# Cross-attention with quantised queries and keys, then a routed low-rank feed-forward

A Trainium2 kernel in raw Bass, and a series of changes to it. Each change is traced through the code, then its result is given.

The kernel programs each engine's queue directly and orders the queues by counting semaphores. A preparation loop projects queries, keys and values, quantises queries and keys through rings of three buffers, and stores the results in DRAM. The main loop runs over 16 heads, four query blocks and three bodies of 15 groups of four key tiles. In it the tensor engine writes scores into three PSUM banks, the scalar engine exponentiates them into the ring `y`, the Pool engine scales `y` into `xh`, and the tensor engine accumulates sums and weighted values in bank 7, while the vector engine finds score maxima for the following head. Once the last head is done, the engines compute the output projection, the routing and the feed-forward part.

## The inputs

The reference program's inputs, by name, type and shape:

~~~text
x: float32 [16, 100, 256]
ctx_2048: float32 [16, 1444, 256]
L0_xattn_Wq: float32 [256, 256]
L0_xattn_bq: float32 [256]
L0_xattn_Wkv: float32 [256, 512]
L0_xattn_bkv: float32 [512]
L0_xattn_Wp: float32 [256, 256]
L0_xattn_bp: float32 [256]
L0_ffn_Wr: float32 [256, 8]
L0_ffn_br: float32 [8]
L0_ffn_W1: float32 [256, 1024]
L0_ffn_b1: float32 [1024]
L0_ffn_W2: float32 [1024, 256]
L0_ffn_b2: float32 [256]
L0_ffn_A1: float32 [8, 16, 256]
L0_ffn_B1: float32 [8, 1024, 16]
L0_ffn_A2: float32 [8, 16, 1024]
L0_ffn_B2: float32 [8, 256, 16]
~~~

## The kernel

This version passes the check below. Parts that the changes do not touch are left out, as marked.

~~~python
from contextlib import ExitStack
import concourse.bass as bass
import numpy as np
from concourse import mybir
F32 = mybir.dt.float32
BF16 = mybir.dt.bfloat16
F16 = mybir.dt.float16
ALU = mybir.AluOpType
ACT = mybir.ActivationFunctionType
AX = mybir.AxisListType
RMAX = bass.bass_isa.ReduceOp.max
ds = bass.ds
P = 128
BATCH, SEQ, D = 16, 100, 256
H, HD = 16, 16
NQ = BATCH * SEQ
NK = 16 * 1444
E, R, FF = 8, 16, 1024
DC = D // P
FC = FF // P
LORA_SCALE = 2.0
EPS = 1e-5
QMAX = 127.0
PMAX = 255.0
SMIN = 1e-8
RNE = 12582912.0
INT_STEP = 2.0 ** -24
QT_TILES = 13
NQP = QT_TILES * P
XTILES = 16
TPS = 4
STEP = TPS * P
Q_STEPS = XTILES // TPS
K_STEPS = NK // STEP
STEPS = Q_STEPS + K_STEPS + 1
RING = 3
LOOP_AT = Q_STEPS + 1
LOOP_N = (STEPS - 1 - RING - LOOP_AT) // RING
BODIES = 12
CHUNKS = 2 * BODIES
CSTEP = 962
CSIZE = NK - (CHUNKS - 1) * CSTEP
CHALF = CSIZE // 2
JOBS = 2 * QT_TILES
BLOCKS, BODY_C = 4, 3
QB = NQ // BLOCKS
GROUPS, GT = 15, 4
BTILES = GROUPS * GT
TILES = BODY_C * BTILES + 1
LASTK = NK - P
DUP = BODY_C * BTILES * P - LASTK
YR = 5
LAG_SUM, LAG_PV = 1, 2
S2_RING = 3
SINGLE = (2, 6, 10, 14)
JOBS_AT = [1 if s in SINGLE else 2 for s in range(GROUPS)]
REGION = BTILES * P
REGIONS = [(0, REGION), (REGION, REGION), (2 * REGION, NK - 2 * REGION)]
KROWS = ((0, 0), (16, 0), (32, 0), (48, 1), (64, 1), (80, 2))
QROWS = ((0, 0), (16, 1), (32, 2), (48, 0), (64, 1), (80, 0))
NROW = 6 * HD
MROW = NROW + 3
SROWS = (0, 16, 32, 64, 80, 96)
HALVES = ((0, 48), (64, 112))
QS_PARTS = ((0, 7), (7, QT_TILES))
VCH = 20
VPARTS = GROUPS // 5
SLOTS_BLOCK = BODY_C * JOBS + 2
SLOTS_HEAD = BLOCKS * SLOTS_BLOCK + 2
assert sum(JOBS_AT) == JOBS and CSIZE % 2 == 0 and DUP == 64
assert Q_STEPS + 1 + RING * LOOP_N <= STEPS - 2
EPI_SLOT = 6
ITEMS = FC * E
BATCH_I = 8
AR, CR = 4, 16
R_STEPS = 8 + 2 * 9 + 1
class Step:
    def __init__(self, first, i=None):
        self.first, self.i = first, i
        self.n = first if i is None else first + RING * i
        self.r = first % RING
    def uses(self, since):
        u = (self.first - since) // RING + 1
        return u if self.i is None else u + self.i
    def __add__(self, k):
        return Step(self.first + k, self.i)
# ... lines 87 to 94 left out
def has(k, first=0):
    return k.i is not None or first <= k.first < STEPS
def build(nc, x, ctx, Wq, bq, Wkv, bkv, Wp, bp, Wr, br, W1, b1, W2, b2, A1, B1, A2, B2, out):
    stack = ExitStack()
    with stack:
        def sem(name):
            return stack.enter_context(nc.semaphore(name))
        def dram(name, shape, dt):
            return nc.dram_tensor(name, shape, dt, kind="Internal").ap()
        def tensors(st):
            return lambda name, shape, dt: st.enter_context(nc.sbuf_tensor(name, shape, dt))
# ... lines 106 to 112 left out
        psum = stack.enter_context(nc.psum_tensor("psum", [P, 8, 512], F32))
# ... lines 114 to 126 left out
        O = sb("O", [SEQ, BLOCKS * H + 1, BLOCKS, HD], F32)
# ... lines 128 to 145 left out
        with ExitStack() as st:
            sb = tensors(st)
            K3 = sb("K3", [P, 2, NK], BF16)
            QT = sb("QT", [P, 3, NQP], BF16)
            QS = sb("QS", [P, NQP], BF16)
# ... lines 151 to 236 left out
        vxw_in = sem("vxw_in")
        main_init, ones_ready, ring_init = sem("main_init"), sem("ones_ready"), sem("ring_init")
        s1_ready, s1_free = sem("s1_ready"), sem("s1_free")
        m_step, m3_ready, mt_copied = sem("m_step"), sem("m3_ready"), sem("mt_copied")
        s2_ready, exp_done = sem("s2_ready"), sem("exp_done")
        summed, summed_x = sem("summed"), sem("summed_x")
        rounded_y, rounded_yx = sem("rounded_y"), sem("rounded_yx")
        table_ready = sem("table_ready")
        pv_done, pv_done_x = sem("pv_done"), sem("pv_done_x")
        evicted, rsum_done = sem("evicted"), sem("rsum_done")
        fw_in, x1_in, out_stored = sem("fw_in"), sem("x1_in"), sem("out_stored")
        b2n_zero, f_const, f_zero = sem("b2n_zero"), sem("f_const"), sem("f_zero")
        w_turned, w_ready, attn_ready = sem("w_turned"), sem("w_ready"), sem("attn_ready")
        o_turned, oT_ready, o_proj, x1_ready = sem("o_turned"), sem("oT_ready"), sem("o_proj"), sem("x1_ready")
        ln2_step, ln2_root, h_turned, hT_ready = sem("ln2_step"), sem("ln2_root"), sem("h_turned"), sem("hT_ready")
        logits, r_step, r_exp, comb_ready = sem("logits"), sem("r_step"), sem("r_exp"), sem("comb_ready")
        comb_turned, combT_ready, comb_spread = sem("comb_turned"), sem("combT_ready"), sem("comb_spread")
# ... lines 254 to 261 left out
        def kv_psum(j):
            return psum[:, 2 + j, :]
        ct_psum, kt_psum = psum[:, 0:2, :], psum[:, 6:8, :]
        def qi_psum(c):
            return psum[:, 2 * c:2 * c + 2, :].rearrange("p a n -> p (a n)").bitcast(BF16)
        def s1_buf(n):
            return psum[:, 2 * (n % 2):2 * (n % 2) + 2, :]
        def s2_bank(j):
            return psum[:, 4 + j % S2_RING, 0:QB]
        ACC = psum[:, 7, 0:QB]
        def block_of(h, b):
            return BLOCKS * h + b
        def groups_before(h, b, c):
            return BODY_C * GROUPS * block_of(h, b) + GROUPS * c
        def tiles_before(h, b, c):
            return TILES * block_of(h, b) + 1 + BTILES * c
        def body_of(h, b, c):
            return BODIES * h + BODY_C * b + c
        PRO_SLOTS = BODIES * JOBS + 2
        def s1_at(h, b, c, pass1):
            if pass1:
                return PRO_SLOTS + SLOTS_HEAD * h + SLOTS_BLOCK * b + JOBS * c
            return PRO_SLOTS + SLOTS_HEAD * (H - 1) + 2 * b
        def bodies(eng, body, head_start=lambda h, pass1: None):
            with eng.Fori(0, H - 1) as h:
                head_start(h, True)
                with eng.Fori(0, BLOCKS) as b:
                    body(h, b, 0, True)
                    with eng.Fori(1, BODY_C) as c:
                        body(h, b, c, True, later=True)
                body(h, None, None, True)
            head_start(H - 1, False)
            with eng.Fori(0, BLOCKS) as b:
                body(H - 1, b, 0, False)
                with eng.Fori(1, BODY_C) as c:
                    body(H - 1, b, c, False, later=True)
        FW = 16 * (10 + E + E * DC)
        T2 = psum[:, 4:6, 0:QB]
        def item(i):
            pair, e, f2 = i // (2 * E), i % (2 * E) // 2, i % 2
            return 2 * pair + f2, e, 2 * (pair % 2) + f2
        def pool_after(pool):
            pool.wait_ge(s1_free, 2 + s1_at(H - 1, BLOCKS, 0, False) + 2)
            pool.memset(b2n[:], 0.0).then_inc(b2n_zero, 1)
            pool.iota(iota_i[:], pattern=[[1, E]], base=0, channel_multiplier=0).then_inc(f_const, 1)
            pool.memset(sel_e[:], 0.0).then_inc(f_zero, 1)
            pool.memset(mask_d[:], 0.0).then_inc(f_zero, 1)
            pool.wait_ge(f_zero, 2)
            pool.affine_select(out=sel_e[:], in_=sel_e[:], compare_op=ALU.not_equal, fill=1.0, base=0,
                               pattern=[[-1, E], [0, P]], channel_multiplier=1).then_inc(f_const, 1)
            seen = 2
            for step, value in ((0, 1.0), (1, -1.0)):
                for r in range(R):
                    m = mask_d[:, step:E]
                    pool.affine_select(out=m, in_=m, compare_op=ALU.not_equal, fill=value, base=-r,
                                       pattern=[[-R, E - step]], channel_multiplier=1).then_inc(f_zero, 1)
                    seen += 1
                    pool.wait_ge(f_zero, seen)
            pool.sem_inc(f_const, 1)
            with pool.Fori(0, BLOCKS) as b:
                for i in range(ITEMS):
                    f, e, _ = item(i)
                    pool.wait_ge(c_made, AR + ITEMS * b + i + 1)
                    if e == 0:
                        if i < 2:
                            pool.wait_ge(block_done, b)
                        pool.sem_inc(pool_passed, 1)
                        pool.tensor_scalar(mix[:, f, :], act_c[:, i % CR, :], 1.0, 0.0, ALU.mult, ALU.add)\
                            .then_inc(mixed, 1)
                    else:
                        pool.wait_ge(mixed, CR + ITEMS * b + i - 1)
                        pool.tensor_tensor(mix[:, f, :], mix[:, f, :], act_c[:, i % CR, :], ALU.add).then_inc(mixed, 1)
        def act_after(act):
# ... lines 335 to 339 left out
            for b in range(BLOCKS):
                act.wait_ge(o_turned, b + 1)
                act.wait_ge(o_proj, b)
                act.activation(oT[:], psum[:, 6:8, 0:QB], ACT.Copy).then_inc(oT_ready, 1)
            act.wait_ge(ln2_step, 7)
            act.activation(st2n[:, 2, :], st2n[:, 1, :], ACT.Sqrt).then_inc(ln2_root, 1)
            for b in range(BLOCKS):
                act.wait_ge(h_turned, b + 1)
                act.activation(hT[:, :, b * QB:(b + 1) * QB], psum[:, 6:8, 0:QB], ACT.Copy).then_inc(hT_ready, 1)
            act.wait_ge(r_step, 3)
            act.activation(lg[:, 1, :, :], lg[:, 0, :, :], ACT.Exp).then_inc(r_exp, 1)
            act.wait_ge(comb_turned, 1)
            act.activation(combT[:].rearrange("p (b n) -> p b n", b=BLOCKS), psum[0:E, 0:4, 0:QB], ACT.Copy)\
                .then_inc(combT_ready, 1)
            with act.Fori(0, BLOCKS) as b:
                for e in range(E):
                    act.wait_ge(comb_spread, E * b + e + 1)
                    if e == 0:
                        act.wait_ge(c_made, AR + ITEMS * b)
                    act.activation(combB[:, e, :], psum[:, e % 4, 0:QB], ACT.Copy).then_inc(combB_ready, 1)
                for i in range(ITEMS):
                    f, e, bank = item(i)
# ... lines 362 to 368 left out
        def dve_after(dve):
            dve.wait_ge(x1_in, 16)
            dve.wait_ge(fw_in, FW)
            rows = O[:, 1:, :, :].rearrange("p (h b) s d -> p (b s) h d", h=H)
            for hh in range(H):
# ... lines 374 to 414 left out
            def per_row(v):
                return v.unsqueeze(2).to_broadcast([SEQ, BATCH, E])
            p, q, s0 = lg[:, 1, :, :], lg[:, 0, :, :], lgs[:, 0, :]
            iota_b = iota_e[:].unsqueeze(1).to_broadcast([SEQ, BATCH, E])
            dve.wait_ge(logits, 1)
            dve.wait_ge(f_const, 3)
            then(dve.tensor_tensor(lg[:, 0, :, :], psum[0:SEQ, 4, 0:BATCH * E].rearrange("p (t e) -> p t e", e=E),
                                   br_r[:].unsqueeze(1).to_broadcast([SEQ, BATCH, E]), ALU.add))
# ... lines 423 to 445 left out
            with dve.Fori(0, BLOCKS) as b:
                dve.wait_ge(combT_ready, 1)
                dve.tensor_copy(combS[:], combT[:, ds(b * QB, QB)]).then_inc(combS_ready, 1)
                dve.wait_ge(t1_ready, b + 1)
                for e in range(E):
# ... lines 451 to 462 left out
                dve.wait_ge(rows_ready, b + 1)
                dve.wait_ge(out_stored, 16 * b)
                dve.tensor_tensor(res[:], psum[0:SEQ, 6:8, :].rearrange("p a (s n) -> p (a s) n", n=D),
                                  x1[:, ds(BLOCKS * b, BLOCKS), :], ALU.add).then_inc(block_done, 1)
        def pe_after(pe):
            pe.wait_ge(fw_in, FW)
            pe.wait_ge(s1_free, 2 + s1_at(H - 1, BLOCKS, 0, False) + 2)
            for c in range(DC):
                last = pe.transpose(psum[:, 0, c * P:(c + 1) * P], a1[:, c * P:(c + 1) * P], identf[:])
# ... lines 472 to 580 left out
        def _(sp):
            sp.dma_start(wkv[:], Wkv.rearrange("(c p) n -> p c n", p=P)).then_inc(weights_in, 16)
            sp.dma_start(wq[:], Wq.rearrange("(c p) n -> p c n", p=P)).then_inc(weights_in, 16)
            sp.dma_start(bkv_r[:], bkv.partition_broadcast(P)).then_inc(weights_in, 16)
            sp.dma_start(bq_r[:], bq.partition_broadcast(P)).then_inc(weights_in, 16)
            full = NQ // P
            sp.dma_start(xn[:, 0:full, :], x_rows[0:full * P, :].rearrange("(t p) d -> p t d", p=P)).then_inc(x_in, 16)
            sp.dma_start(xn[0:NQ - full * P, full, :], x_rows[full * P:NQ, :]).then_inc(x_in, 16)
            def key_row(k):
                if k.i is None and k.first == STEPS - 1:
                    return NK - STEP
                return (k.n - Q_STEPS) * STEP
# ... lines 593 to 625 left out
            def slot(k):
                load(k + RING)
                store_v(k)
                store_k(k + -1)
# ... lines 630 to 636 left out
            def load_region(head, parity, r):
                at, size = REGIONS[r]
                for row, i in KROWS:
                    sp.dma_start(K3[row:row + HD, parity, at:at + size],
                                 kT_d[i, ds(head * HD, HD), at:at + size]).then_inc(k_in[r], 16)
            def load_q(head, ring):
                for row, i in QROWS:
                    sp.dma_start(QT[row:row + HD, ring, :], qT_d[i, ds(head * HD, HD), 0:NQP]).then_inc(q_in, 16)
# ... lines 645 to 649 left out
            def load_k1(head, cp, j):
                for k, (top, end) in enumerate(HALVES):
                    keys = ds((2 * cp + j) * CSTEP + k * CHALF, CHALF)
                    sp.dma_start(K1[top:end, j, 0:CHALF], kT_d[:, ds(head * HD, HD), keys]).then_inc(k1_in[j], 16)
            def after_job(slot):
                sp.wait_ge(s1_ready, slot + 1)
# ... lines 656 to 696 left out
            def next_values(h, b, c, last, head_end):
                carry = 0 if last else (BODY_C * b + c + 1) // BODIES
                base = s1_at(h, b, c, True) + 2
                nxt = BODY_C * b + c + 1
                head = h + 1 + nxt // BODIES
                for q in range(VPARTS):
                    if not last and q == 0:
                        after_job(base + QT_TILES - 1)
                        load_k1(head % H, nxt % BODIES, 0)
                    if not last and q == 1 and head_end:
                        after_job(base + QT_TILES + QS_PARTS[0][1] - 1)
                        load_qs((h + 2) % H, 0)
                    if not last and q == 2:
                        after_job(base + JOBS - 1)
                        load_k1(head % H, nxt % BODIES, 1)
                        if head_end:
                            load_qs((h + 2) % H, 1)
                    sp.wait_ge(pv_done, YR + groups_before(h, b, c) + 5 * (q + 1))
                    sp.dma_start(vwin[:, q, :, :].rearrange("p t d -> p (t d)"),
                                 v_d[ds((h + carry) * 9 + 3 * ((c + 1) % BODY_C) + q, 1), :, :]
                                 .rearrange("a p n -> (a p) n")).then_inc(v_in[q], 16)
            def blocks(h, b, last, refill):
                head = (h if last else h + (b + 1) // BLOCKS)
                for c in range(BODY_C):
                    next_values(h, b, c, last, refill and c == BODY_C - 1)
                    if c == 0:
                        sp.wait_ge(pv_done_x, block_of(h, b) + 1)
                        sp.dma_start(vxw[:], vx_d[ds(head, 1), :, :].rearrange("a p n -> (a p) n"))\
                            .then_inc(vxw_in, 16)
                    if refill:
                        nxt = (h + 2) % H
                        load_region(nxt, h % 2, c)
            with sp.Fori(0, H - 1) as h:
                sp.wait_ge(q_in, 96 * (h + 2))
                load_q((h + 2) % H, (h + 2) % 3)
                with sp.Fori(0, BLOCKS - 1) as b:
                    blocks(h, b, False, False)
                blocks(h, BLOCKS - 1, False, True)
            with sp.Fori(0, BLOCKS) as b:
                blocks(H - 1, b, True, False)
            for j in range(2):
                sp.wait_ge(k1_in[j], 32 * (BODIES * H + 1))
            for piece in range(2):
                sp.wait_ge(qs_in[piece], 96 * (H + 1))
            sp.wait_ge(s1_free, 2 + s1_at(H - 1, BLOCKS, 0, False) + 2)
            sp.dma_start(x1[:], x.rearrange("b s d -> s b d")).then_inc(x1_in, 16)
            sp.dma_start(wp[:], Wp.rearrange("(c p) n -> p c n", p=P)).then_inc(fw_in, 16)
            sp.dma_start(bp_r[:], bp.partition_broadcast(SEQ)).then_inc(fw_in, 16)
            sp.dma_start(wr[:], Wr.rearrange("(c p) n -> p c n", p=P)).then_inc(fw_in, 16)
            sp.dma_start(br_r[:], br.partition_broadcast(SEQ)).then_inc(fw_in, 16)
            sp.dma_start(w1[:], W1.rearrange("(c p) n -> p c n", p=P)).then_inc(fw_in, 16)
            sp.dma_start(w2[:], W2.rearrange("(c p) n -> p c n", p=P)).then_inc(fw_in, 16)
            sp.dma_start(b1c[:], b1.rearrange("(c p) -> p c", p=P), allow_slow_non_contiguous=True).then_inc(fw_in, 16)
            sp.dma_start(b2_r[:], b2.partition_broadcast(E)).then_inc(fw_in, 16)
            sp.dma_start(a1[:], A1.rearrange("e r d -> (e r) d")).then_inc(fw_in, 16)
            sp.dma_start(a2[:], A2.rearrange("e r f -> (e r) f")).then_inc(fw_in, 16)
            sp.wait_ge(b2n_zero, 1)
            for e in range(E):
                sp.dma_start(b1n[:, :, e, :], B1[e].rearrange("(c p) r -> p c r", p=P)).then_inc(fw_in, 16)
            for e in range(E):
                for c in range(DC):
                    sp.dma_start(b2n[:, c, e // 4, e % 4, 0:R], B2[e, c * P:(c + 1) * P, :]).then_inc(fw_in, 16)
            with sp.Fori(0, BLOCKS) as b:
                sp.wait_ge(block_done, b + 1)
                sp.dma_start(out.rearrange("b s d -> s b d")[:, ds(BLOCKS * b, BLOCKS), :], res[:]).then_inc(out_stored, 16)
            sp.wait_ge(out_stored, 16 * BLOCKS)
        @block.gpsimd
        def _(pool):
            pool.memset(identf[:], 0.0).then_inc(zeroed, 1)
            pool.memset(identb[:], 0.0).then_inc(zeroed, 1)
            pool.memset(sel[:], 0.0).then_inc(zeroed, 1)
            for w in (ones, ones_x):
                pool.memset(w[:, 0:HD], 0.0).then_inc(zeroed, 1)
                pool.memset(w[:, HD:HD + 1], INT_STEP).then_inc(zeroed, 1)
            pool.memset(xn[:, QT_TILES:XTILES, :], 0.0).then_inc(zeroed, 1)
            pool.wait_ge(zeroed, 8)
            pool.memset(xn[NQ % P:P, QT_TILES - 1, :], 0.0).then_inc(zeroed, 1)
            pool.wait_ge(zeroed, 9)
            diag = dict(compare_op=ALU.not_equal, fill=1.0, base=0, pattern=[[-1, P]], channel_multiplier=1)
            pool.affine_select(out=identf[:], in_=identf[:], **diag).then_inc(ident_ready, 1)
            pool.affine_select(out=identb[:], in_=identb[:], **diag).then_inc(ident_ready, 1)
            for g in range(4):
                pool.affine_select(out=sel[:], in_=sel[:], compare_op=ALU.not_equal, fill=1.0,
                                   base=-32 * g, pattern=[[-1, HD + 1]], channel_multiplier=1).then_inc(zeroed, 1)
                pool.wait_ge(zeroed, 10 + g)
            pool.memset(ones_x[0:DUP, :], 0.0).then_inc(ident_ready, 1)
            def slot(k):
                if has(k):
                    pool.wait_ge(inv_done, k.n + 1)
                    if k.i is not None or k.first >= RING:
                        pool.wait_ge(k_turned, k.n - RING + 1)
                    view = kv[:, k.r, :, 0:D].rearrange("p t (h d) -> p t h d", h=H)
                    out3 = kq[:, k.r, :, :].rearrange("p (t h) d -> p t h d", t=TPS)
                    for t in range(TPS):
                        last = pool.tensor_tensor(
                            out3[:, t, :, :], view[:, t, :, :],
                            kinv[:, k.r, t * H:(t + 1) * H].unsqueeze(2).to_broadcast([P, H, HD]), ALU.mult)
                    last.then_inc(scaled, 1)
                    pool.wait_ge(rounded_k, k.n + 1)
                    if k.i is None and k.first < Q_STEPS:
                        pool.wait_ge(qi_kept, k.first + 1)
                    pool.tensor_tensor(kq[:, k.r, :, :], kq[:, k.r, :, :],
                                       kscale[:, k.r, :].unsqueeze(2).to_broadcast([P, TPS * H, HD]), ALU.mult)\
                        .then_inc(kprime, 1)
                j = k + -1
                if has(j):
                    pool.wait_ge(part1, j.n + 1)
                    if j.i is not None or j.first >= RING:
                        pool.wait_ge(k_stored[j.r], 48 * (j.uses(j.r) - 1))
                    pool.tensor_tensor(part[2][:, j.r, :, :], rest[:, j.r, :, :], part[1][:, j.r, :, :], ALU.subtract)\
                        .then_inc(part2, 1)
# ... lines 808 to 826 left out
            pool.wait_ge(ones_ready, 2)
            pool.memset(y[:, YR - LAG_SUM:YR, :, :], 1.0).then_inc(ring_init, 1)
            pool.memset(xh[:, YR - LAG_PV:YR, :, :], 0.0).then_inc(ring_init, 1)
            pool.wait_ge(ring_init, 2)
            def body(h, b, c, pass1, later=False):
                if b is None:
                    return
                if not later:
                    pool.wait_ge(exp_done, S2_RING + tiles_before(h, b, 0))
                    pool.wait_ge(pv_done_x, block_of(h, b))
                    pool.sem_inc(pool_passed, 1)
                    pool.tensor_scalar(xhx[:], yx[:], INT_STEP, 0.0, ALU.mult, ALU.add).then_inc(rounded_yx, 1)
                for g in range(GROUPS):
                    pool.wait_ge(exp_done, S2_RING + tiles_before(h, b, c) + GT * (g + 1))
                    pool.wait_ge(pv_done, groups_before(h, b, c) + g + 1)
                    pool.sem_inc(pool_passed, 1)
                    pool.tensor_scalar(xh[:, g % YR, :, :], y[:, g % YR, :, :], INT_STEP, 0.0, ALU.mult, ALU.add)\
                        .then_inc(rounded_y, 1)
            bodies(pool, body)
            pool_after(pool)
        @block.scalar
        def _(act):
# ... lines 849 to 853 left out
            def slot(k):
                j = k + 1
                if has(j):
                    act.wait_ge(src_turned, j.n + 1)
                    if j.i is not None or j.first >= RING:
                        act.wait_ge(projected, TPS * (j.n - RING + 1))
                    act.activation(srcT[:, j.r, :, :], ct_psum, ACT.Copy).then_inc(src_copied, 1)
                j = k + -1
                if has(j):
                    act.wait_ge(k_turned, j.n + 1)
                    if j.i is not None or j.first >= RING:
                        act.wait_ge(k_stored[j.r], 48 * (j.uses(j.r) - 1))
                        act.wait_ge(part2, j.n - RING + 1)
                    act.activation(part[0][:, j.r, :, :], kt_psum, ACT.Copy).then_inc(part0, 1)
                    act.wait_ge(rest0, j.n + 1)
                    act.activation(part[1][:, j.r, :, :], rest[:, j.r, :, :], ACT.Copy).then_inc(part1, 1)
            prep_slots(act, slot)
            act.wait_ge(qi_turned, 1)
# ... lines 872 to 883 left out
            act.wait_ge(vo_stored, 16 * 9)
            act.wait_ge(main_init, 1)
            act.wait_ge(ring_init, 2)
            act.activation(yx[:, 0:1], ones[:, 0:1], ACT.Exp).then_inc(table_ready, 1)
            act.wait_ge(table_ready, 1)
            def body(h, b, c, pass1, later=False):
                if b is None:
                    mt_copy(h + 1, s1_at(h, BLOCKS, 0, True))
                    return
                if not later:
                    act.wait_ge(s2_ready, tiles_before(h, b, 0))
                    act.wait_ge(summed_x, block_of(h, b))
                    act.wait_ge(rounded_yx, block_of(h, b))
                    act.activation(yx[:], s2_bank(S2_RING - 1), ACT.Exp).then_inc(exp_done, 1)
                for s in range(GROUPS):
                    if not later and s == LAG_PV:
                        act.wait_ge(summed, YR + groups_before(h, b, 0))
                        act.wait_ge(pv_done, YR + groups_before(h, b, 0))
                        act.wait_ge(rsum_done, block_of(h, b))
                        act.activation(acc_s[:], ACC, ACT.Copy).then_inc(evicted, 1)
                    act.wait_ge(summed, groups_before(h, b, c) + s + 1)
                    act.wait_ge(rounded_y, groups_before(h, b, c) + s + 1)
                    for j in range(GT):
                        act.wait_ge(s2_ready, tiles_before(h, b, c) + GT * s + j + 1)
                        act.activation(y[:, s % YR, j, :], s2_bank(GT * s + j), ACT.Exp).then_inc(exp_done, 1)
            bodies(act, body)
            act.wait_ge(summed, YR + groups_before(H, 0, 0))
            act.wait_ge(pv_done, YR + groups_before(H, 0, 0))
            act.wait_ge(rsum_done, BLOCKS * H)
            act.activation(acc_s[:], ACC, ACT.Copy).then_inc(evicted, 1)
            act_after(act)
        @block.vector
        def _(dve):
            dve.wait_ge(x_in, 32)
            dve.wait_ge(zeroed, 9)
            xq = xn[:, 0:QT_TILES, :]
            dve.tensor_reduce(stat[:, 0, :], xq, AX.X, ALU.add).then_inc(ln_step, 1)
# ... lines 921 to 938 left out
            def slot(k):
                if has(k):
                    query = k.i is None and k.first < Q_STEPS
                    width = D if query else 2 * D
                    bias = bq_r if query else bkv_r
                    if not query and (k.i is not None or k.first >= Q_STEPS + RING):
                        dve.wait_ge(v_stored[k.r], 16 * (k.uses(Q_STEPS + (k.r - Q_STEPS) % RING) - 1))
                    if k.i is not None or k.first >= RING:
                        dve.wait_ge(kprime, k.n - RING + 1)
                    for j in range(TPS):
                        dve.wait_ge(projected, TPS * k.n + j + 1)
                        dve.tensor_tensor(kv[:, k.r, j, 0:width], kv_psum(j)[:, 0:width], bias[:], ALU.add)\
                            .then_inc(biased, 1)
                    dve.wait_ge(biased, TPS * (k.n + 1))
                    dve.tensor_reduce(kinv[:, k.r, :].rearrange("p (t h) -> p t h", t=TPS),
                                      kv[:, k.r, :, 0:D].rearrange("p t (h d) -> p t h d", h=H), AX.X, ALU.max,
                                      apply_absolute_value=True).then_inc(abs_done, 1)
                    dve.wait_ge(abs_done, k.n + 1)
                    dve.tensor_scalar(kscale[:, k.r, :], kinv[:, k.r, :], 1.0 / QMAX, SMIN, ALU.mult, ALU.max)\
                        .then_inc(scale_done, 1)
                    dve.wait_ge(scale_done, k.n + 1)
                    dve.reciprocal(kinv[:, k.r, :], kscale[:, k.r, :]).then_inc(inv_done, 1)
                    if not query:
                        dve.wait_ge(v_max, k.n - Q_STEPS)
                        dve.tensor_reduce(vmax4[:], kv[:, k.r, :, D:2 * D].rearrange("p t d -> p d t"), AX.X,
                                          ALU.max, apply_absolute_value=True).then_inc(v_step_max, 1)
                j = k + -1
                if has(j):
                    dve.wait_ge(part0, j.n + 1)
                    if j.i is not None or j.first >= RING:
                        dve.wait_ge(part2, j.n - RING + 1)
                    dve.tensor_tensor(rest[:, j.r, :, :], kt_psum, part[0][:, j.r, :, :], ALU.subtract)\
                        .then_inc(rest0, 1)
                if has(k):
                    if not query:
                        dve.wait_ge(v_step_max, k.n - Q_STEPS + 1)
                        dve.tensor_tensor(vmax[:], vmax[:], vmax4[:], ALU.max).then_inc(v_max, 1)
                    dve.wait_ge(scaled, k.n + 1)
                    dve.tensor_scalar(kq[:, k.r, :, :], kq[:, k.r, :, :], RNE, -RNE, ALU.add, ALU.add)\
                        .then_inc(rounded_k, 1)
                    if query:
                        dve.tensor_scalar(qstep[:, :, TPS * k.first:TPS * (k.first + 1)],
                                          kscale[:, k.r, :].rearrange("p (t h) -> p h t", t=TPS), -1.0, None, ALU.mult)\
                            .then_inc(qs_kept, 1)
                        n = min(TPS, QT_TILES - TPS * k.first)
                        dve.wait_ge(rounded_k, k.n + 1)
                        dve.tensor_copy(qint[:, TPS * k.first:TPS * k.first + n, :].rearrange("p t d -> p (t d)"),
                                        kq[:, k.r, 0:n * H, :].rearrange("p h d -> p (h d)")).then_inc(qi_kept, 1)
# ... lines 987 to 991 left out
            dve.wait_ge(k_turned, STEPS)
            dve.memset(ACC, 1.0).then_inc(main_init, 1)
            wait_prep_stores(dve)
            def job(cp, t, j, at, n):
                dve.wait_ge(s1_ready, at + n + 1)
                dve.tensor_reduce(mpart[:, t, ds(2 * cp + j, 1)], s1_buf(n)[:, :, 0:CHALF], AX.XY, ALU.max)\
                    .then_inc(s1_free, 1)
            def maxima(head, at):
                dve.wait_ge(s1_free, 2 + at)
                steps = 6 * head
                dve.tensor_reduce(mx[:, 0, :], mpart[:], AX.X, ALU.max).then_inc(m_step, 1)
# ... lines 1003 to 1030 left out
            def outputs(B, at, n):
# ... lines 1032 to 1035 left out
                dve.tensor_tensor(O[:, ds(B, 1), :, :].rearrange("p a s d -> p (a s) d"), view[:, :, 0:HD],
                                  rsum[:].unsqueeze(2).to_broadcast([SEQ, BLOCKS, HD]), ALU.mult).then_inc(s1_free, 2)
            def body(h, b, c, pass1, later=False):
                if b is None:
                    maxima(h + 1, s1_at(h, BLOCKS, 0, True))
# ... lines 1041 to 1044 left out
                n = done = 0
                for s in range(GROUPS):
                    if pass1:
                        for _ in range(JOBS_AT[s]):
# ... lines 1049 to 1055 left out
            bodies(dve, body)
            outputs(BLOCKS * H, s1_at(H - 1, BLOCKS, 0, False), 0)
            dve_after(dve)
        @block.tensor
        def _(pe):
            pe.wait_ge(ident_ready, 3)
            pe.wait_ge(zeroed, 9)
            pe.wait_ge(xn_ready, 2)
            pe.wait_ge(weights_in, 64)
            pe.wait_ge(wq_scaled, 2)
            def slot(k):
                j = k + 1
                if has(j):
                    query = j.i is None and j.first < Q_STEPS
                    if not query:
                        pe.wait_ge(src_in[j.r], 16 * j.uses(Q_STEPS + (j.r - Q_STEPS) % RING))
                    if j.i is not None or j.first >= 1:
                        pe.wait_ge(src_copied, j.n)
                    for c in range(DC):
                        for t in range(TPS):
                            rows = xn[:, TPS * j.first + t, c * P:(c + 1) * P] if query else src[:, j.r, t, c * P:(c + 1) * P]
                            last = pe.transpose(ct_psum[:, c, t * P:(t + 1) * P], rows, identf[:])
                    last.then_inc(src_turned, 1)
                if has(k):
                    query = k.i is None and k.first < Q_STEPS
                    width = D if query else 2 * D
                    pe.wait_ge(src_copied, k.n + 1)
                    for t in range(TPS):
                        if k.i is not None or k.first >= 1:
                            pe.wait_ge(biased, TPS * (k.n - 1) + t + 1)
                        for c in range(DC):
                            w = wq[:, c, :] if query else wkv[:, c, :]
                            last = pe.matmul(kv_psum(t)[:, 0:width], srcT[:, k.r, c, t * P:(t + 1) * P], w,
                                             start=(c == 0), stop=(c == DC - 1))
                        last.then_inc(projected, 1)
                j = k + -1
                if has(j):
                    pe.wait_ge(kprime, j.n + 1)
                    if j.i is not None or j.first >= 1:
                        pe.wait_ge(rest0, j.n)
                    for c in range(DC):
                        for t in range(TPS):
                            rows = kq[:, j.r, t * H + c * H // DC:t * H + (c + 1) * H // DC, :].rearrange("p h d -> p (h d)")
                            last = pe.transpose(kt_psum[:, c, t * P:(t + 1) * P], rows, identf[:])
                    last.then_inc(k_turned, 1)
# ... lines 1101 to 1107 left out
            last.then_inc(qi_turned, 1)
            def job(head, cp, t, j, at, n, first=False):
                if t == 0:
                    pe.wait_ge(k1_in[j], 32 * (BODIES * head + cp + 1))
                for piece in range(2):
                    if first and j == 0 and t == QS_PARTS[piece][0]:
                        pe.wait_ge(qs_in[piece], 96 * (head + 1))
                pe.wait_ge(s1_free, at + n + 1)
                for k in range(2):
                    top, end = HALVES[k]
                    last = pe.matmul(s1_buf(n)[:, k, 0:CHALF], QS[top:end, t * P:(t + 1) * P], K1[top:end, j, 0:CHALF],
                                     start=True, stop=True)
                last.then_inc(s1_ready, 1)
            def maxima(head, at):
                pe.wait_ge(m3_ready, head + 1)
                pe.wait_ge(s1_free, at + 2)
                pe.transpose(psum[0:3 * QT_TILES, 0, :].bitcast(BF16)[:, 0:P], m3[:].rearrange("p a t -> p (a t)"),
                             identb[:]).then_inc(s1_ready, 2)
            pe.wait_ge(main_init, 1)
            pe.wait_ge(src_copied, STEPS)
            pe.wait_ge(biased, TPS * STEPS)
            pe.wait_ge(rest0, STEPS)
            pe.sem_inc(s1_free, 2)
            pe.sem_inc(exp_done, S2_RING)
            pe.sem_inc(summed, YR - LAG_SUM)
            pe.sem_inc(rounded_y, YR)
            pe.sem_inc(pv_done, YR - LAG_PV)
            with pe.Fori(0, BODIES) as cp:
                for n in range(JOBS):
                    job(0, cp, n % QT_TILES, n // QT_TILES, JOBS * cp, n, first=True)
# ... lines 1138 to 1141 left out
            def turn_out(B, at, n):
                pe.wait_ge(evicted, B + 1)
                pe.wait_ge(s1_free, at + n + 1)
                for s in range(BLOCKS):
                    last = pe.matmul(s1_buf(n)[0:SEQ, 0, 32 * s:32 * s + HD + 1], acc_s[:, s * SEQ:(s + 1) * SEQ], sel[:],
                                     start=True, stop=True, skip_group_check=True)
                last.then_inc(s1_ready, 2)
            def sum_group(T, g, start):
                if g >= 0:
                    pe.wait_ge(exp_done, S2_RING + T + GT * (g + 1))
                for j in range(GT):
                    last = pe.matmul(ACC[32 * j:32 * j + HD + 1, :], ones[:], y[:, g % YR, j, :],
                                     start=(start and j > 0), stop=True, skip_group_check=True)
                last.then_inc(summed, 1)
            def value_group(before, g):
                if g >= 0 and g % 5 == 0:
                    pe.wait_ge(v_in[g // 5], 16 * (before + 1))
                pe.wait_ge(rounded_y, YR + g + 1 + GROUPS * before)
                for j in range(GT):
                    last = pe.matmul(ACC[32 * j:32 * j + HD, :], vwin[:, g % GROUPS // 5, GT * (g % 5) + j, :],
                                     xh[:, g % YR, j, :],
                                     start=False, stop=True, skip_group_check=True)
                last.then_inc(pv_done, 1)
            def body(h, b, c, pass1, later=False):
# ... lines 1166 to 1171 left out
                T = tiles_before(h, b, c)
                queries = QT[0:MROW, h % 3, ds(b * QB, QB)]
                done = extra = 0
                def score_tile(s, j):
                    if s < GROUPS:
                        t = GT * s + j
                        pe.wait_ge(exp_done, T + t + 1)
                        pe.matmul(s2_bank(t), K3[0:MROW, h % 2, ds(c * REGION + t * P, P)], queries,
                                  start=True, stop=True).then_inc(s2_ready, 1)
                def next_jobs(count):
                    nonlocal done
                    for _ in range(count if pass1 else 0):
                        job(h + 1, BODY_C * b + c, done % QT_TILES, done // QT_TILES, at, done + extra, not later)
                        done += 1
                for s in range(GROUPS):
                    if s == 0 and not later:
                        pe.wait_ge(exp_done, T + S2_RING - 1)
                        pe.matmul(s2_bank(S2_RING - 1), K3[0:MROW, h % 2, LASTK:NK], queries, start=True, stop=True)\
                            .then_inc(s2_ready, 1)
                    score_tile(s, 0)
                    score_tile(s, 1)
# ... lines 1193 to 1195 left out
                    g = s - LAG_SUM
                    if not later and g == 1:
                        pe.wait_ge(evicted, block_of(h, b) + 1)
                        pe.wait_ge(exp_done, S2_RING + T)
                        pe.matmul(ACC[0:HD + 1, :], ones_x[:], yx[:], start=True, stop=True, skip_group_check=True)\
                            .then_inc(summed_x, 1)
                        sum_group(T, 0, True)
                    if later or g != 0:
                        sum_group(T, g, False)
                    g = s - LAG_PV
                    if not later and g == 1:
                        pe.wait_ge(vxw_in, 16 * (block_of(h, b) + 1))
                        pe.wait_ge(rounded_yx, block_of(h, b) + 1)
                        pe.matmul(ACC[0:HD, :], vxw[:], xhx[:], start=False, stop=True,
                                  skip_group_check=True).then_inc(pv_done_x, 1)
                        value_group(body_of(h, b, c), 0)
# ... lines 1212 to 1216 left out
            def head_start(h, pass1):
                pe.wait_ge(m_in, 16 * (h + 1))
                pe.wait_ge(q_in, 96 * (h + 1))
                for r in range(3):
                    pe.wait_ge(k_in[r], 96 * (h + 1))
                pe.sem_inc(pe_passed, 1)
            bodies(pe, body, head_start)
            pe.wait_ge(exp_done, S2_RING + tiles_before(H, 0, 0) - 1)
            for g in range(-LAG_SUM, 0):
                sum_group(0, g, False)
            for g in range(-LAG_PV, 0):
                value_group(body_of(H, 0, 0), g)
            turn_out(BLOCKS * H, s1_at(H - 1, BLOCKS, 0, False), 0)
            pe_after(pe)
_INS = ['x', 'ctx_2048', 'L0_xattn_Wq', 'L0_xattn_bq', 'L0_xattn_Wkv', 'L0_xattn_bkv', 'L0_xattn_Wp', 'L0_xattn_bp',
        'L0_ffn_Wr', 'L0_ffn_br', 'L0_ffn_W1', 'L0_ffn_b1', 'L0_ffn_W2', 'L0_ffn_b2', 'L0_ffn_A1', 'L0_ffn_B1',
        'L0_ffn_A2', 'L0_ffn_B2']
_OUTS = [((16, 100, 256), 'float32')]
def kernel(**inputs):
# ... lines 1236 to 1238 left out
    from concourse.bass_utils import run_bass_kernel_spmd as _run
    nc = _bacc.Bacc("TRN2", target_bir_lowering=False, num_devices=1)
    arrays, args = {}, []
    for name in _INS:
        a = _np.ascontiguousarray(inputs[name])
        arrays[f"in_{name}_dram"] = a
        args.append(nc.dram_tensor(f"in_{name}_dram", a.shape, _mybir.dt.from_np(a.dtype), kind="ExternalInput").ap())
    for i, (shape, dtype) in enumerate(_OUTS):
        dt = _mybir.dt.from_np(_np.dtype(dtype))
        args.append(nc.dram_tensor(f"out_{i}_dram", shape, dt, kind="ExternalOutput").ap())
# ... lines 1249 to 1253 left out
~~~

## The check

Each version is built for the chip and then run in the instruction-level simulator with its race detector on. The run must end, and the outputs must be finite and agree with the reference within bounds. A version can fail by a data race (a PSUM bank conflict among them), a semaphore race, a deadlock, NaN or inf, wrong values, a read of memory that it has not written, or a refusal by the build. The simulator fills memory that was never written with NaN and refuses most reads of bytes that still belong to an earlier tile.

## Change 1, to the kernel above

~~~diff
--- before.py
+++ after.py
@@ -49,7 +49,7 @@
 TILES = BODY_C * BTILES + 1
 LASTK = NK - P
 DUP = BODY_C * BTILES * P - LASTK
-YR = 5
+YR = 3
 LAG_SUM, LAG_PV = 1, 2
 S2_RING = 3
 SINGLE = (2, 6, 10, 14)
@@ -266,6 +266,8 @@
             return psum[:, 2 * c:2 * c + 2, :].rearrange("p a n -> p (a n)").bitcast(BF16)
         def s1_buf(n):
             return psum[:, 2 * (n % 2):2 * (n % 2) + 2, :]
+        def s2_banks(t, count):
+            return psum[:, 4 + t % S2_RING:4 + t % S2_RING + count, 0:QB]
         def s2_bank(j):
             return psum[:, 4 + j % S2_RING, 0:QB]
         ACC = psum[:, 7, 0:QB]
@@ -895,7 +897,7 @@
                     act.wait_ge(summed_x, block_of(h, b))
                     act.wait_ge(rounded_yx, block_of(h, b))
                     act.activation(yx[:], s2_bank(S2_RING - 1), ACT.Exp).then_inc(exp_done, 1)
-                for s in range(GROUPS):
+                def group_start(s):
                     if not later and s == LAG_PV:
                         act.wait_ge(summed, YR + groups_before(h, b, 0))
                         act.wait_ge(pv_done, YR + groups_before(h, b, 0))
@@ -903,9 +905,15 @@
                         act.activation(acc_s[:], ACC, ACT.Copy).then_inc(evicted, 1)
                     act.wait_ge(summed, groups_before(h, b, c) + s + 1)
                     act.wait_ge(rounded_y, groups_before(h, b, c) + s + 1)
-                    for j in range(GT):
-                        act.wait_ge(s2_ready, tiles_before(h, b, c) + GT * s + j + 1)
-                        act.activation(y[:, s % YR, j, :], s2_bank(GT * s + j), ACT.Exp).then_inc(exp_done, 1)
+                rows = y[:].rearrange("p r t q -> p (r t) q")
+                for t in range(0, BTILES, S2_RING):
+                    for first, count in ((t, 2), (t + 2, 1)):
+                        for u in range(first, first + count):
+                            if u % GT == 0:
+                                group_start(u // GT)
+                        act.wait_ge(s2_ready, tiles_before(h, b, c) + first + count)
+                        at = first % (YR * GT)
+                        act.activation(rows[:, at:at + count, :], s2_banks(first, count), ACT.Exp).then_inc(exp_done, count)
             bodies(act, body)
             act.wait_ge(summed, YR + groups_before(H, 0, 0))
             act.wait_ge(pv_done, YR + groups_before(H, 0, 0))
~~~

The change cuts YR to 3 and has the scalar engine exponentiate score tiles alternately two and one at a time, with group waits moved into group_start. Two things are to be checked: whether each pair occupies adjacent banks in s2_banks and adjacent rows of y without wrapping, and whether the waits in group_start precede the first write to each y slot without closing a cycle with the tensor and Pool engines.

With YR = 3, `y` flattens to 12 rows, and tile u belongs in row u % 12, the row that `g % YR` and j select. Pairs start at 0, 3, ..., 57, so `at` is 0, 3, 6 or 9 and a pair ends by row 10; singles take rows 2, 5, 8 and 11. A pair's start is a multiple of `S2_RING`, so pairs read banks 4 and 5 and singles bank 6. The `s2_ready` wait includes the pair's last tile, and `then_inc(exp_done, count)` keeps one count per tile.

`group_start` runs before the activation holding tile 4s. `summed` and `rounded_y` stand at G + 4 after group G, so its waits for G + 1 name group G - 3, the slot's former user. For pair (15, 16) it runs ahead of tile 15 but needs only group 1, which ends at tile 7. `sum_group` for group s - 1 may need a tile paired with 4s; `score_tile(s, 0)` precedes it on the tensor engine. The eviction at s = 2 asks for 3 + `groups_before`, earlier blocks' groups only. `pv_done` opens at 1 and two lagging groups raise it to 3, so the Pool engine's wait for G + 1 names group G - 3 for `xh` too. Each of these waits points backwards.

Verdict: it passes the check.

Result: the version passed the check.

## Change 2, to the kernel above

~~~diff
--- before.py
+++ after.py
@@ -776,9 +776,12 @@
             pool.affine_select(out=identf[:], in_=identf[:], **diag).then_inc(ident_ready, 1)
             pool.affine_select(out=identb[:], in_=identb[:], **diag).then_inc(ident_ready, 1)
             for g in range(4):
-                pool.affine_select(out=sel[:], in_=sel[:], compare_op=ALU.not_equal, fill=1.0,
-                                   base=-32 * g, pattern=[[-1, HD + 1]], channel_multiplier=1).then_inc(zeroed, 1)
-                pool.wait_ge(zeroed, 10 + g)
+                pool.affine_select(out=sel[:, 0:HD], in_=sel[:, 0:HD], compare_op=ALU.not_equal, fill=1.0,
+                                   base=-32 * g, pattern=[[-1, HD]], channel_multiplier=1).then_inc(zeroed, 1)
+                pool.wait_ge(zeroed, 8 + 2 * g)
+                pool.affine_select(out=sel[:, HD:HD + 1], in_=sel[:, HD:HD + 1], compare_op=ALU.not_equal, fill=1.0,
+                                   base=-32 * g, pattern=[[-1, 1]], channel_multiplier=1).then_inc(zeroed, 1)
+                pool.wait_ge(zeroed, 9 + 2 * g)
             pool.memset(ones_x[0:DUP, :], 0.0).then_inc(ident_ready, 1)
             def slot(k):
                 if has(k):
@@ -832,12 +835,12 @@
                 if b is None:
                     return
                 if not later:
-                    pool.wait_ge(exp_done, S2_RING + tiles_before(h, b, 0))
+                    pool.wait_ge(exp_done, 2 + tiles_before(h, b, 0))
                     pool.wait_ge(pv_done_x, block_of(h, b))
                     pool.sem_inc(pool_passed, 1)
                     pool.tensor_scalar(xhx[:], yx[:], INT_STEP, 0.0, ALU.mult, ALU.add).then_inc(rounded_yx, 1)
                 for g in range(GROUPS):
-                    pool.wait_ge(exp_done, S2_RING + tiles_before(h, b, c) + GT * (g + 1))
+                    pool.wait_ge(exp_done, 2 + tiles_before(h, b, c) + GT * (g + 1))
                     pool.wait_ge(pv_done, groups_before(h, b, c) + g + 1)
                     pool.sem_inc(pool_passed, 1)
                     pool.tensor_scalar(xh[:, g % YR, :, :], y[:, g % YR, :, :], INT_STEP, 0.0, ALU.mult, ALU.add)\
~~~

The change builds sel with two affine_select calls per step, one for columns 0:HD and one for column HD, with new zeroed counts, and replaces S2_RING by 2 in the Pool engine's exp_done waits. Two things are to be checked: whether sel gets the same ones, each select ordered after the one it reads, and whether the exp_done waits cover the last tile of yx and y read.

`zeroed` has reached 9 when the loop begins: eight memsets, then one more, with `pool.wait_ge(zeroed, 9)` passed above it. In step g the first select raises it to 10 + 2g and the second to 11 + 2g, while the waits behind them ask for 8 + 2g and 9 + 2g. At g = 0 these are 8 and 9, true before either select has finished. At g = 1 the select with base -32 reads `sel[:, 0:HD]`, which the g = 0 select wrote, and no wait covers that write. The race detector refuses the read. The Trainium skill's GPSIMD Engine Reference names as possibly stale the partitions a different core wrote; here each core rereads its own, so the breach is of the check's rule.

The tensor engine still opens `exp_done` with 3. In block 0 the wait before `xhx` becomes 2 + 1 = 3, met with no exponential done, and each group's wait stops at tile 4g + 2 although four tiles of `y` are read. This second fault lies in the main loop, behind the building of `sel`, so the race on `sel` is met first.

Verdict: it fails with a data race.

Result: the version failed with a data race.

~~~text
RaceCondition: Single-core race (core 0)
READ(sel) without proper synchronization with prior op WRITE(sel) which is Pool instruction #17, but this READ is only synchronized with Pool instructions through #13.
Prior Instruction I-1319 :  PL TensorScalarAffineSelect out=[dt.float32@sel_set:[[17, 128], [1, 16]]] in=[R[Pool_val_1065353216_1320], dt.float32@sel_set:[[17, 128], [1, 16]]] base=0 pattern=[[-1, 16]] channel_multiplier=1 compare_op=AluOpType.not_equal fill_value=nan  update:S[zeroed]++1
Current Instruction I-1327 :  PL TensorScalarAffineSelect out=[dt.float32@sel_set:[[17, 128], [1, 16]]] in=[R[Pool_val_1065353216_1328], dt.float32@sel_set:[[17, 128], [1, 16]]] base=-32 pattern=[[-1, 16]] channel_multiplier=1 compare_op=AluOpType.not_equal fill_value=nan  update:S[zeroed]++1
~~~

## Change 3, to the kernel above

~~~diff
--- before.py
+++ after.py
@@ -244,7 +244,7 @@
         table_ready = sem("table_ready")
         pv_done, pv_done_x = sem("pv_done"), sem("pv_done_x")
         evicted, rsum_done = sem("evicted"), sem("rsum_done")
-        fw_in, x1_in, out_stored = sem("fw_in"), sem("x1_in"), sem("out_stored")
+        fw_in, x1_in, out_stored, loads_done = sem("fw_in"), sem("x1_in"), sem("out_stored"), sem("loads_done")
         b2n_zero, f_const, f_zero = sem("b2n_zero"), sem("f_const"), sem("f_zero")
         w_turned, w_ready, attn_ready = sem("w_turned"), sem("w_ready"), sem("attn_ready")
         o_turned, oT_ready, o_proj, x1_ready = sem("o_turned"), sem("oT_ready"), sem("o_proj"), sem("x1_ready")
@@ -301,23 +301,6 @@
             pair, e, f2 = i // (2 * E), i % (2 * E) // 2, i % 2
             return 2 * pair + f2, e, 2 * (pair % 2) + f2
         def pool_after(pool):
-            pool.wait_ge(s1_free, 2 + s1_at(H - 1, BLOCKS, 0, False) + 2)
-            pool.memset(b2n[:], 0.0).then_inc(b2n_zero, 1)
-            pool.iota(iota_i[:], pattern=[[1, E]], base=0, channel_multiplier=0).then_inc(f_const, 1)
-            pool.memset(sel_e[:], 0.0).then_inc(f_zero, 1)
-            pool.memset(mask_d[:], 0.0).then_inc(f_zero, 1)
-            pool.wait_ge(f_zero, 2)
-            pool.affine_select(out=sel_e[:], in_=sel_e[:], compare_op=ALU.not_equal, fill=1.0, base=0,
-                               pattern=[[-1, E], [0, P]], channel_multiplier=1).then_inc(f_const, 1)
-            seen = 2
-            for step, value in ((0, 1.0), (1, -1.0)):
-                for r in range(R):
-                    m = mask_d[:, step:E]
-                    pool.affine_select(out=m, in_=m, compare_op=ALU.not_equal, fill=value, base=-r,
-                                       pattern=[[-R, E - step]], channel_multiplier=1).then_inc(f_zero, 1)
-                    seen += 1
-                    pool.wait_ge(f_zero, seen)
-            pool.sem_inc(f_const, 1)
             with pool.Fori(0, BLOCKS) as b:
                 for i in range(ITEMS):
                     f, e, _ = item(i)
~~~

The change declares a semaphore loads_done and deletes from pool_after the opening wait and the instructions that fill b2n, iota_i, sel_e and mask_d. Two things are to be checked: whether b2n_zero and f_const still reach the counts that the sync and vector engines wait for, and whether b2n, iota_i, sel_e and mask_d are still written before they are read.

The removed lines held `pool.memset(b2n[:], 0.0).then_inc(b2n_zero, 1)` and three increments of `f_const`: the iota, the `sel_e` select and `pool.sem_inc(f_const, 1)`. `pool_after` now starts with its loop, whose first wait asks for `c_made` at AR + 1 = 5. The sync engine issues ten loads, `wp` to `a2`, worth 160 on `fw_in`, and then stands at `sp.wait_ge(b2n_zero, 1)` with the count at 0. Eight `b1n` and sixteen `b2n` loads lie below that line, so 384 of FW = 16 * 34 = 544 never arrive. `pe_after` opens with `pe.wait_ge(fw_in, FW)`, and `dve_after` has the same wait second. Both engines park behind a sync engine whose signal has been deleted.

`iota_i`, `sel_e` and `mask_d` lose the instructions that filled them, and the `b2n` loads write only `0:R` of the last dimension, so the zeros around them are gone too. `dve.wait_ge(f_const, 3)` has likewise lost its three increments. These faults stay unmet, because the `fw_in` wait opens `pe_after` and comes earlier in `dve_after`.

Verdict: it deadlocks.

Result: the version deadlocked.

~~~text
DeadlockException: Deadlock detected!
simulate(): machine quiescent with 19 timeline(s) still parked — deadlock:
  core 0 I-10614: parked on SemWait { wait: SyncWait { sync_type: semaphore, id: 185, ant_name: Some("fw_in"), wait_mode: sem_ge_imm, wait_value: Some(544), wait_reg: None }, receive_overhead_ns: 12 }
  core 0 I-1258: parked on SemWait { wait: SyncWait { sync_type: semaphore, id: 189, ant_name: Some("b2n_zero"), wait_mode: sem_ge_imm, wait_value: Some(1), wait_reg: None }, receive_overhead_ns: 0 }
  core 0 I-2124: parked on SemWait { wait: SyncWait { sync_type: semaphore, id: 216, ant_name: Some("c_made"), wait_mode: sem_ge_reg, wait_value: None, wait_reg: Some("Pool_tmp_2120") }, receive_overhead_ns: 8 }
[cut]
~~~
